# A change to a kernel

A Trainium2 kernel in Tile for eight cores. Each change is traced through the code before it is run; then its result is given, and at the end why.

## The inputs

From the reference program:

~~~python
kernel_name = 'mk_decoder_preln_d1_seqx_r4_c810b8'
~~~

The reference program's inputs, by name, type and shape, before any split over the cores:

~~~text
x: bfloat16 [4, 512, 512]
ctx_512: bfloat16 [4, 512, 128]
L0_attn_w_norm: bfloat16 [512]
L0_attn_W_in: bfloat16 [2576, 512]
L0_attn_w_conv: bfloat16 [1024, 1, 4]
L0_attn_dt_bias: bfloat16 [16]
L0_attn_A_log: bfloat16 [16]
L0_attn_W_h2i: bfloat16 [1024, 16]
L0_attn_W_out: bfloat16 [512, 1024]
L0_ffn_gate_w: bfloat16 [512, 16]
L0_ffn_expert_bias: bfloat16 [16]
L0_ffn_shared_gate_w: bfloat16 [512, 256]
L0_ffn_shared_up_w: bfloat16 [512, 256]
L0_ffn_shared_down_w: bfloat16 [256, 512]
L0_ffn_experts_gate_up: bfloat16 [16, 512, 512]
L0_ffn_experts_down: bfloat16 [16, 256, 512]
~~~

## The kernel

This version passes the check below. Parts that the changes do not touch are left out, as marked.

~~~python
import concourse.bass as bass
import concourse.tile as tile
from concourse import mybir
from concourse.dve_ops import TENSOR_MUL_SAT, TENSOR_SCALAR_MUL_SAT
from concourse.masks import make_identity
from concourse.replica_groups import get_cc_xor_peer_info
BF = mybir.dt.bfloat16
F32 = mybir.dt.float32
I32 = mybir.dt.int32
F16 = mybir.dt.float16
AF = mybir.ActivationFunctionType
OP = mybir.AluOpType
AX = mybir.AxisListType
GROUPS = [list(range(8))]
BIG = 3.0e38
LN_EPS = 1e-5
RMS_EPS = 1.1920929e-07
def input_shard_spec():
    return {
        "x": (("core_a", "core_b"), None, None),
        "ctx_512": (("core_a", "core_b"), None, None),
    }
def kernel(tc, ins, outs):
# ... lines 24 to 27 left out
    const = tc.alloc_tile_pool(name="const", bufs=1)
    def T(shape, dt, name):
        return const.tile(shape, dt, name=name)
    early = tc.alloc_tile_pool(name="early", bufs=1)
    def E(shape, dt, name):
        return early.tile(shape, dt, name=name)
# ... lines 34 to 84 left out
    NE = 9
    GU = T([128, NE + 1, 4, 512], BF, "GU")
    DN = T([128, NE + 1, 2, 512], BF, "DN")
# ... lines 88 to 90 left out
    def load_experts(lo, hi):
        for e in range(lo, hi):
            nc.sync.dma_start(out=GU[:, e, :, :], in_=ins["L0_ffn_experts_gate_up"][e, :, :].rearrange("(k p) f -> p k f", p=128))
            nc.sync.dma_start(out=DN[:, e, :, :], in_=ins["L0_ffn_experts_down"][e, :, :].rearrange("(k p) d -> p k d", p=128))
# ... lines 95 to 99 left out
    ident = T([128, 128], BF, "ident")
# ... lines 101 to 110 left out
    ones = T([128, 128], BF, "ones")
    nc.vector.memset(ones[:], 1.0)
    ci = T([1, 40], I32, "ci")
    for i, v in ((32, 1), (33, 256), (34, 4), (35, 2), (36, 768), (37, 260)):
        nc.vector.memset(ci[:, i : i + 1], v)
    cmin = T([1, 32], F32, "cmin")
# ... lines 117 to 175 left out
    KT = T([128, 4, 2, 512], BF, "KT")
    def evac(eng, out_ap, in_ap):
        if eng == "v":
            nc.vector.tensor_copy(out=out_ap, in_=in_ap)
        else:
            nc.scalar.copy(out=out_ap, in_=in_ap)
    ps1 = tc.alloc_tile_pool(name="ps1", bufs=1, space=bass.MemoryType.PSUM)
    def trp(shape, name="tr"):
        return ps1.tile(shape, BF, name=name, tag="tr", bufs=3)
    def mmp(shape, name="mm"):
        return ps1.tile(shape, F32, name=name, tag="mm", bufs=4)
# ... lines 187 to 221 left out
    pm = ps1.tile([128, 512], F32, name="pm", tag="pm", bufs=1)
    def xi(t):
        p = mmp([128, 512])
        for k in range(4):
            nc.tensor.matmul(p[:], lhsT=WxiT[:, k, t * 128 : (t + 1) * 128], rhs=xnT[:, k, :], start=(k == 0), stop=(k == 3))
        evac("v", xip[:, t, 4:516], p[:])
    def conv(t):
        pc = mmp([128, 512])
        for j in range(4):
            nc.tensor.matmul(pc[:], lhsT=diag[:, t * 4 + j, :], rhs=xip[:, t, 1 + j : 513 + j], start=(j == 0), stop=(j == 3))
        nc.scalar.activation(out=xs_i[:, t, :], in_=pc[:], func=AF.Silu)
    def mean(t):
        nc.tensor.matmul(pm[:], lhsT=selm[:, t, :, :].rearrange("p h n -> p (h n)"), rhs=xs_i[:, t, :], start=(t == 0), stop=(t == 3))
    def wz_T(q, eng):
        pt = trp([128, 4, 2, 128])
        for k in range(4):
            for r in range(2):
                nc.tensor.transpose(pt[:, k, r, :], Wz[:, 2 * q + r, k * 128 : (k + 1) * 128], ident[:])
        evac(eng, WzT[:, :, q * 256 : (q + 1) * 256].rearrange("p k (r c) -> p k r c", r=2), pt[:])
    zs = E([128, 8, 256], BF, "zs")
    def z_proj(q):
        p = mmp([128, 2, 256])
        for r in range(2):
            it = 2 * q + r
            for k in range(4):
                nc.tensor.matmul(
                    p[:, r, :], lhsT=WzT[:, k, it * 128 : (it + 1) * 128], rhs=xnT[:, k, bass.ds(s_pe * 256, 256)],
                    start=(k == 0), stop=(k == 3),
                )
        nc.scalar.activation(out=zs[:, 2 * q : 2 * q + 2, :], in_=p[:], func=AF.Silu)
    def wo_T(q, eng):
        pt = trp([128, 2, 4, 128])
        for r in range(2):
            it = 2 * q + r
            for t in range(4):
                nc.tensor.transpose(pt[:, r, t, :], Wo[:, t, it * 128 : (it + 1) * 128], ident[:])
        evac(eng, WoT[:, 2 * q : 2 * q + 2, :], pt[:].rearrange("p r t c -> p r (t c)"))
    def wh_T(hg, eng):
        pt = trp([8, 8, 128])
        for it in range(8):
            nc.tensor.transpose(pt[:, it, :], Wh[:, it, hg * 8 : (hg + 1) * 8], ident[:])
        evac(eng, WhT[:, hg, :], pt[:].rearrange("p t c -> p (t c)"))
    xi(0)
    xi(1)
# ... lines 266 to 275 left out
    nbo = E([128, 2], F32, "nbo")
    nc.vector.tensor_scalar(out=rso[:], in0=mvo[:, :, 1], scalar1=LN_EPS, scalar2=None, op0=OP.add)
    nc.gpsimd.tensor_tensor(out=rso[:], in0=rso[:], in1=nhalf[:, 0:2], op=OP.pow)
    ctxp = E([128, 4, 8, 32], BF, "ctxp")
# ... lines 280 to 282 left out
    ksq = E([128, 4, 128], F32, "ksq")
    nc.gpsimd.tensor_tensor(out=ksq[:], in0=ctx[:], in1=ctx[:], op=OP.mult)
    x1 = T([128, 2, 512], F32, "x1")
    qp = T([128, 2, 2, 4, 4, 32], BF, "qp")
    V = T([128, 4, 8, 17], BF, "V")
    nc.gpsimd.tensor_copy(out=V[:], in_=ctxp[:, :, :, 0:17])
    nc.gpsimd.tensor_scalar(out=gwf[:], in0=gw[:], scalar1=0.5, scalar2=None, op0=OP.mult)
    nc.gpsimd.tensor_scalar(out=ebf[:], in0=ebias[:], scalar1=0.5, scalar2=None, op0=OP.add)
    nc.gpsimd.affine_select(
        out=tri[:], in_=ones[:], pattern=[[1, 128]], compare_op=OP.is_ge, fill=0.0, base=0, channel_multiplier=-1
    )
    nc.gpsimd.iota(iot1[:], pattern=[[1, 16]], base=0, channel_multiplier=0, allow_small_or_imprecise_dtypes=True)
    nc.gpsimd.iota(iot2[:], pattern=[[1, 512]], base=1, channel_multiplier=0, allow_small_or_imprecise_dtypes=True)
    for a in sgs:
        nc.gpsimd.memset(a[:], 0.0)
# ... lines 298 to 304 left out
    dtB = E([128, 512], F32, "dtB")
    nc.vector.tensor_tensor(out=dtB[:], in0=dts[:], in1=pB[:], op=OP.mult)
    conv(3)
    nc.vector.scalar_tensor_tensor(out=nbo[:], in0=mvo[:, :, 0], scalar=-1.0, in1=rso[:], op0=OP.mult, op1=OP.mult)
    nc.vector.tensor_scalar(out=rso[:], in0=rso[:], scalar1=1.0, scalar2=None, op0=OP.add)
    xres = E([128, 2, 512], F32, "xres")
    for t in range(2):
        nc.scalar.activation(
            out=xres[:, t, :], in_=x_own[:, t, :], func=AF.Identity, scale=rso[:, t : t + 1], bias=nbo[:, t : t + 1]
        )
    for t in range(4):
        mean(t)
    u = E([128, 512], F32, "u")
    nc.vector.tensor_tensor(out=u[:], in0=dtB[:], in1=pm[:], op=OP.mult)
    hs = E([128, 512], F32, "hs")
    nc.vector.tensor_tensor_scan(out=hs[:], data0=dA[:], data1=u[:], initial=0.0, op0=OP.mult, op1=OP.add)
    pC = mmp([128, 512])
    for k in range(4):
# ... lines 323 to 325 left out
    hC = E([128, 512], BF, "hC")
    nc.vector.tensor_tensor(out=hC[:], in0=hs[:], in1=pC[:], op=OP.mult)
    wz_T(2, "v")
    py = mmp([8, 512])
    nc.tensor.matmul(py[:], lhsT=sely[:], rhs=hC[:], start=True, stop=True)
    yT = E([8, 512], BF, "yT")
    nc.vector.tensor_copy(out=yT[:], in_=py[:])
# ... lines 333 to 338 left out
    nc.sync.dma_start(out=seen[:], in_=yev[:, :, 0])
    load_experts(3, NE)
    z_proj(0)
    gsum = E([128, 16], F32, "gsum")
# ... lines 343 to 346 left out
    uns = T([1, 1], I32, "uns")
    nc.vector.tensor_reduce(out=gsum[:], in_=gwf[:].rearrange("p k e -> p e k"), axis=AX.X, op=OP.add)
    pg = mmp([128, 16])
    nc.tensor.matmul(pg[:], lhsT=onef[:], rhs=gsum[:], start=True, stop=True)
    nc.vector.tensor_copy(out=gcs[:], in_=pg[:])
    nc.vector.tensor_reduce(out=kn2[:], in_=ksq[:].rearrange("p t (h d) -> p t h d", d=16), axis=AX.X, op=OP.add)
    nc.vector.tensor_reduce(out=kmx[:], in_=kn2[:].rearrange("p t h -> p (t h)"), axis=AX.X, op=OP.max)
    wz_T(3, "v")
    z_proj(1)
    pk = mmp([1, 128])
    nc.tensor.transpose(pk[:], kmx[:], identf[:])
    nc.vector.tensor_reduce(out=kall[:], in_=pk[:], axis=AX.X, op=OP.max)
    nc.vector.tensor_scalar(out=uns[:], in0=kall[:], scalar1=(75.0 * 4.0) ** 2 / 512.0, scalar2=None, op0=OP.is_le)
    nc.vector.tensor_scalar(out=uns[:], in0=uns[:], scalar1=-1.0, scalar2=1.0, op0=OP.mult, op1=OP.add)
    wh_T(0, "v")
    wh_T(1, "v")
# ... lines 363 to 369 left out
    for q in range(4):
        p = mmp([128, 2, 256])
        for r in range(2):
            it = 2 * q + r
            for hg in range(2):
                nc.tensor.matmul(
                    p[:, r, :], lhsT=WhT[:, hg, it * 128 : (it + 1) * 128], rhs=yflat[:, bass.ds(base + hg * 512, 256)],
                    start=(hg == 0), stop=(hg == 1),
                )
        nc.vector.tensor_tensor(out=gT[:, 2 * q : 2 * q + 2, :], in0=p[:], in1=zs[:, 2 * q : 2 * q + 2, :], op=OP.mult)
        if q == 0:
            wo_T(2, "a")
        if q == 1:
            wo_T(3, "a")
    def keys():
        pt = trp([128, 2, 4, 128])
        for j in range(2):
            for kt in range(4):
                nc.tensor.transpose(pt[:, j, kt, :], ctxp[:, kt, 4 * j : 4 * j + 4, :].rearrange("p h c -> p (h c)"), ident[:])
        for r in range(4):
            evac("a", KT[32 * r : 32 * r + 32, r, :, :], pt[32 * r : 32 * r + 32].rearrange("p j t c -> p j (t c)"))
    qT = T([128, 2, 2, 4, 128], BF, "qT")
    st1 = T([128, 2, 6], F32, "st1")
    mv1 = T([128, 2, 2], F32, "mv1")
    rs1 = T([128, 2], F32, "rs1")
    def inv_std(rs, var, eps):
        nc.vector.tensor_scalar(out=rs, in0=var, scalar1=eps[0], scalar2=eps[1], op0=OP.mult, op1=OP.add)
        nc.gpsimd.tensor_tensor(out=rs, in0=rs, in1=nhalf[:, 0:1], op=OP.pow)
    def out_proj(t):
        po = mmp([128, 512])
        for it in range(8):
            nc.tensor.matmul(po[:], lhsT=gT[:, it, t * 128 : (t + 1) * 128], rhs=WoT[:, it, :], start=(it == 0), stop=(it == 7))
        nc.vector.tensor_tensor(out=x1[:, t, :], in0=po[:], in1=xres[:, t, :], op=OP.add)
    def queries(t):
        nc.vector.bn_stats(out=st1[:, t, :], in_=x1[:, t, :])
        nc.vector.bn_aggr(out=mv1[:, t, :], in_=st1[:, t, :])
        inv_std(rs1[:, t : t + 1], mv1[:, t, 1:2], (16.0, 16.0 * LN_EPS))
        for j in range(2):
            nc.vector.tensor_scalar(
                out=qp[:, t, j, :, :, 0:16].rearrange("p g r d -> p r g d"),
                in0=x1[:, t, j * 256 : (j + 1) * 256].rearrange("p (r g d) -> p r g d", r=4, g=4),
                scalar1=mv1[:, t, 0:1], scalar2=rs1[:, t : t + 1], op0=OP.subtract, op1=OP.mult,
            )
    def q_transposes(t, tp):
        for j in range(2):
            for g in range(4):
                nc.tensor.transpose(tp[:, j, g, :], qp[:, t, j, g, :, :].rearrange("p r c -> p (r c)"), ident[:])
        nc.vector.tensor_copy(out=qT[:, t, :, :, :], in_=tp[:])
    keys()
    out_proj(0)
    queries(0)
    out_proj(1)
    warm = E([128, 1], F32, "warm")
    nc.scalar.activation(out=warm[:], in_=zs[:, 7, 255:256], func=AF.Exp, scale=0.0)
    stage1.__exit__(None, None, None)
    engs = [mybir.EngineType.PE, mybir.EngineType.DVE, mybir.EngineType.Activation]
    on, k256, k4, k2, k768, k260 = nc.values_load_multi_w_load_instructions(
        ci[0:1, 32:38], engines=engs, min_val=1, max_val=768, skip_runtime_bounds_check_because="constants"
    )[1]
    unsafe = nc.values_load(uns[0:1, 0:1], min_val=0, max_val=1, skip_runtime_bounds_check_because="flag is 0 or 1")
    rmx = T([128, 2, 4, 4], F32, "rmx")
    ps1.release()
    early.release()
    ps2 = tc.alloc_tile_pool(name="ps2", bufs=1, space=bass.MemoryType.PSUM, reuse_waits="tile")
    x2 = T([128, 2, 512], F32, "x2")
    pp = tc.alloc_tile_pool(name="pp", bufs=1, reuse_waits="tile")
    def L(shape, dt, name):
        return pp.tile(shape, dt, name=name)
    GU2 = L([128, 16 - NE, 4, 512], BF, "GU2")
    DN2 = L([128, 16 - NE, 2, 512], BF, "DN2")
    for e in range(NE, 16):
        nc.sync.dma_start(out=GU2[:, e - NE, :, :], in_=ins["L0_ffn_experts_gate_up"][e, :, :].rearrange("(k p) f -> p k f", p=128))
        nc.sync.dma_start(out=DN2[:, e - NE, :, :], in_=ins["L0_ffn_experts_down"][e, :, :].rearrange("(k p) d -> p k d", p=128))
    W = [(GU, DN, e) if e < NE else (GU2, DN2, e - NE) for e in range(16)]
    st2 = L([128, 2, 8, 6], F32, "st2")
    mv2 = L([128, 2, 2], F32, "mv2")
    rs2 = L([128, 2], F32, "rs2")
    x2T = L([128, 2, 4, 128], F32, "x2T")
    hb = L([128, 2, 4, 128], BF, "hb")
    hT = L([128, 4, 256], BF, "hT")
    sco = L([128, 2, 16], F32, "sco")
    cen = L([128, 2, 16], F32, "cen")
    lgt = L([128, 2, 16], F32, "lgt")
# ... lines 453 to 455 left out
    i8f = L([128, 2, 8], F32, "i8f")
    oh = L([128, 2, 2, 16], F32, "oh")
    after = L([128, 2, 2, 16], F32, "after")
    sel = L([128, 2, 32], BF, "sel")
    comb = L([128, 2, 2, 16], F32, "comb")
    wsl = L([128, 2, 2], F32, "wsl")
    den = L([128, 2], F32, "den")
    def small(shape, name, dt=F32):
        return ps2.tile(shape, dt, name=name, tag="O", bufs=2)
    PTs, Os = {}, {}
    def scores(t, kv, gp):
        j, r = kv // 4, kv % 4
        S = ps2.tile([128, 4, 2, 128], F32, name="S", tag="S", bufs=3)
        for kt in range(4):
            nc.tensor.matmul(
                S[:, kt, :, :], lhsT=KT[:, r, j, kt * 128 : (kt + 1) * 128],
                rhs=qT[:, t, j, 2 * gp : 2 * gp + 2, :], start=True, stop=True,
            )
        PT = pp.tile([128, 4, 2, 128], BF, name="PT", tag="PT", bufs=3)
        nc.scalar.activation(out=PT[:], in_=S[:], func=AF.Exp)
        PTs[t, kv, gp] = PT
    def values(t, kv, gp):
        if gp == 0:
            Os[t, kv] = small([128, 96], "O")
        O, PT = Os[t, kv][:, 0:68].rearrange("p (g d) -> p g d", g=4), PTs.pop((t, kv, gp))
        for g in range(2):
            for kt in range(4):
                nc.tensor.matmul(
                    O[:, 2 * gp + g, :], lhsT=PT[:, kt, g, :], rhs=V[:, kt, kv, :], start=(kt == 0), stop=(kt == 3)
                )
        if gp == 0:
            return
        rd = pp.tile([128, 4, 1], F32, name="rd", tag="rd", bufs=2)
        nc.vector.reciprocal(out=rd[:], in_=O[:, :, 16:17])
        at = pp.tile([128, 4, 16], F32, name="at", tag="at", bufs=2)
        nc.vector.tensor_tensor(out=at[:], in0=O[:, :, 0:16], in1=rd[:].to_broadcast([128, 4, 16]), op=OP.mult)
        c = slice(kv * 64, (kv + 1) * 64)
        nc.vector.tensor_tensor(out=x2[:, t, c], in0=x1[:, t, c], in1=at[:].rearrange("p g d -> p (g d)"), op=OP.add)
        nc.vector.bn_stats(out=st2[:, t, kv, :], in_=x2[:, t, c])
        if kv % 2 and (t, kv) != (1, 7):
            flip(t, kv // 2, small([128, 128], "px"))
    def flip(t, k, px):
        nc.tensor.transpose(px[:], x2[:, t, k * 128 : (k + 1) * 128], identf[:])
        nc.vector.tensor_copy(out=x2T[:, t, k, :], in_=px[:])
    def logits(t, k, plg):
        nc.tensor.matmul(plg, lhsT=x2T[:, t, k, :], rhs=gwf[:, k, :], start=True, stop=True)
        if k == 0:
            nc.vector.tensor_copy(out=lgt[:, t, :], in_=plg)
        elif k < 3:
            nc.vector.tensor_tensor(out=lgt[:, t, :], in0=lgt[:, t, :], in1=plg, op=OP.add)
        else:
            nc.vector.tensor_tensor(out=cen[:, t, :], in0=plg, in1=cen[:, t, :], op=OP.subtract)
    def stats(t):
        nc.vector.bn_aggr(out=mv2[:, t, :], in_=st2[:, t, :, :].rearrange("p a b -> p (a b)"))
        inv_std(rs2[:, t : t + 1], mv2[:, t, 1:2], (1.0, LN_EPS))
        nc.vector.scalar_tensor_tensor(
            out=cen[:, t, :], in0=gcs[:], scalar=mv2[:, t, 0:1], in1=lgt[:, t, :], op0=OP.mult, op1=OP.subtract
        )
    def route(t, early=lambda: None):
        nc.scalar.activation(out=sco[:, t, :], in_=cen[:, t, :], func=AF.Tanh, scale=rs2[:, t : t + 1])
        early()
        nc.vector.scalar_tensor_tensor(
            out=bia[:, t, :], in0=sco[:, t, :], scalar=0.5, in1=ebf[:], op0=OP.mult, op1=OP.add
        )
        nc.vector.max(out=m8[:, t, :], in_=bia[:, t, :])
        nc.vector.max_index(out=i8[:, t, :], in_max=m8[:, t, :], in_values=bia[:, t, :])
        nc.vector.tensor_copy(out=i8f[:, t, 0:2], in_=i8[:, t, 0:2])
        nc.vector.tensor_tensor(
            out=oh[:, t, :, :], in0=iot1[:].unsqueeze(1).to_broadcast([128, 2, 16]),
            in1=i8f[:, t, 0:2].unsqueeze(2).to_broadcast([128, 2, 16]), op=OP.is_equal,
        )
        nc.vector.tensor_tensor(
            out=after[:, t, :, :], in0=iot1[:].unsqueeze(1).to_broadcast([128, 2, 16]),
            in1=i8f[:, t, 0:2].unsqueeze(2).to_broadcast([128, 2, 16]), op=OP.is_gt,
        )
        nc.vector.tensor_tensor(out=sel[:, t, 0:16], in0=oh[:, t, 0, :], in1=oh[:, t, 1, :], op=OP.add)
        nc.vector.tensor_tensor(out=sel[:, t, 16:32], in0=after[:, t, 0, :], in1=after[:, t, 1, :], op=OP.add)
    def normed(t):
        nc.vector.tensor_scalar(
            out=hb[:, t, :, :], in0=x2[:, t, :].rearrange("p (k d) -> p k d", k=4), scalar1=mv2[:, t, 0:1],
            scalar2=rs2[:, t : t + 1], op0=OP.subtract, op1=OP.mult,
        )
    def hidden(t, ph):
        for k in range(4):
            nc.tensor.transpose(ph[:, k, :], hb[:, t, k, :], ident[:])
        if t:
            nc.scalar.copy(out=hT[:, :, t * 128 : (t + 1) * 128], in_=ph)
        else:
            nc.vector.tensor_copy(out=hT[:, :, t * 128 : (t + 1) * 128], in_=ph)
    def weights(t):
        nc.vector.tensor_scalar(out=sco[:, t, :], in0=sco[:, t, :], scalar1=0.5, scalar2=0.5, op0=OP.mult, op1=OP.add)
        nc.vector.tensor_tensor(
            out=comb[:, t, :, :], in0=oh[:, t, :, :], in1=sco[:, t, :].unsqueeze(1).to_broadcast([128, 2, 16]), op=OP.mult
        )
        nc.vector.tensor_reduce(out=wsl[:, t, :], in_=comb[:, t, :, :], axis=AX.X, op=OP.add)
        nc.vector.tensor_tensor(out=den[:, t : t + 1], in0=wsl[:, t, 0:1], in1=wsl[:, t, 1:2], op=OP.add)
        nc.vector.tensor_scalar(out=den[:, t : t + 1], in0=den[:, t : t + 1], scalar1=1e-20, scalar2=None, op0=OP.add)
        nc.vector.reciprocal(out=den[:, t : t + 1], in_=den[:, t : t + 1])
        nc.vector.tensor_scalar(out=wsl[:, t, :], in0=wsl[:, t, :], scalar1=den[:, t : t + 1], scalar2=None, op0=OP.mult)
    def guard(t):
        with tc.If(unsafe):
            for j in range(2):
                for g in range(4):
                    for r in range(4):
                        pS = ps2.tile([128, 512], F32, name="pS", tag="S", bufs=3)
                        nc.tensor.matmul(pS[:], lhsT=qT[:, t, j, g, :], rhs=KT[:, r, j, :], start=True, stop=True)
                        nc.vector.tensor_reduce(out=rmx[:, j, g, r : r + 1], in_=pS[:], axis=AX.X, op=OP.max)
            nc.vector.tensor_scalar(
                out=qp[:, t, :, :, :, 16].rearrange("p b c d -> p (b c) d"), in0=rmx[:].rearrange("p b c d -> p (b c) d"),
                scalar1=-1.0, scalar2=None, op0=OP.mult,
            )
            q_transposes(t, small([128, 2, 4, 128], "tq", BF))
# ... lines 568 to 572 left out
    for i, unit in enumerate(units):
# ... lines 574 to 576 left out
        if i > 2:
            t, kv, gp = units[i - 3]
            if gp == 1 and kv % 2 and kv < 7:
                logits(t, kv // 2, Os[t, kv + 1][:, 72:88])
        if i:
            values(*units[i - 1])
        if i == 20:
            stats(0)
            logits(0, 3, small([128, 16], "plg")[:])
            route(0)
            normed(0)
            hidden(0, small([128, 4, 128], "ph", BF)[:])
            weights(0)
    values(*units[-1])
    ps2.release()
    ps3 = tc.alloc_tile_pool(name="ps3", bufs=1, space=bass.MemoryType.PSUM, reuse_waits="tile")
    YY = ps3.tile([128, 4, 256], F32, name="YY", tag="YY", bufs=1)
    B = [ps3.tile([128, 2, 256], F32, name="B%d" % i, tag="B%d" % i, bufs=1) for i in range(6)]
    Bf = [b[:].rearrange("p a b -> p (a b)") for b in B]
    YYf = YY[:].rearrange("p a b -> p (a b)")
    xs2 = L([128, 4, 768], BF, "xs2")
    xg = [L([128, 4, 256], BF, "xg%d" % i) for i in range(8)]
    YT = L([128, 4, 768], BF, "YT")
    P = L([128, 2, 512], BF, "P")
    P1 = L([128, 2, 512], BF, "P1")
    PW = L([128, 2, 512], BF, "PW")
    prod = L([128, 2, 2, 16], F32, "prod")
    pj = L([128, 2, 2], F32, "pj")
    aS = L([128, 2, 256], BF, "aS")
    nc.gpsimd.memset(xs2[:, :, 512:514], 0.0)
    engs = [mybir.EngineType.PE, mybir.EngineType.DVE, mybir.EngineType.Activation]
    Q = xg[5][:].rearrange("p a b -> p (a b)").rearrange("p (t b s) -> p t b s", t=2, b=4)
    Yb = [xg[b][:].rearrange("p a b -> p (a b)")[:, 0:512] for b in range(4)]
    mine = xg[4][:].rearrange("p a b -> p (a b)").rearrange("p (t d) -> p t d", t=2)
    sp = [nc.tensor.shape_register(e) for e in range(16)]
    sa = [nc.scalar.shape_register(e) for e in range(32)]
    sv = [nc.vector.shape_register(e) for e in range(32)]
    aTs = [L([128, 2, 256], BF, "aT%d" % i) for i in range(3)]
    s_x, s_up, s_silu, s_mul, s_down, s_put, s_q, s_qe, s_yt, s_ye, s_yv, s_acc, s_mine = [
        tc.alloc_semaphore("s_" + n)
        for n in ("x", "up", "silu", "mul", "down", "put", "q", "qe", "yt", "ye", "yv", "acc", "mine")
    ]
    def pattern(eng, regs, e, rows):
        eng.move_shape(regs, [[(on, cnt[e]), r, (on, on), (on, on)] for r in rows])
    def copy(out, in_):
        return nc.vector.custom_op(TENSOR_SCALAR_MUL_SAT, out=out, in0=in_, s0=1.0, s1=1.0, imm2=BIG)
    def fetch(e):
        r = sv[4 * (e % 7) : 4 * (e % 7) + 4]
        pattern(nc.vector, r, e, [(k768, k4), (k256, k4), (k260, k2), (k256, k2)])
        if e >= 8:
            nc.vector.wait_ge(s_up, e - 7)
        copy(xg[e % 8][:].shape_from_register(r[1]), xs2[:, :, bass.ds(off_v[e], 256)].shape_from_register(r[0])).then_inc(s_x, 1)
    def up_bank(e):
        return (4, 2, 0)[e % 3]
    def up(e):
        nc.tensor.wait_ge(s_x, e + 1)
        if e >= 3:
            nc.tensor.wait_ge(s_mul, e - 2)
        for m in range(4):
            for k in range(4):
                i = nc.tensor.matmul(
                    B[up_bank(e) + m // 2][:, m % 2, :].shape_from_register(sp[e]),
                    lhsT=W[e][0][:, W[e][2], k, m * 128 : (m + 1) * 128],
                    rhs=xg[e % 8][:, k, :].shape_from_register(sp[e]), start=(k == 0), stop=(k == 3),
                )
        i.then_inc(s_up, 1)
    def act(e):
        sg = sgs[e % 3][:, :, 0:256]
        pattern(nc.scalar, [sa[2 * e], sa[2 * e + 1]], e, [(k256, k2), (k260, k2)])
        nc.scalar.wait_ge(s_up, e + 1)
        nc.scalar.activation(
            out=sg.shape_from_register(sa[2 * e + 1]), in_=B[up_bank(e)][:].shape_from_register(sa[2 * e]), func=AF.Silu
        ).then_inc(s_silu, 1)
    def mul(e):
        r = sv[4 * (e % 7) : 4 * (e % 7) + 4]
        nc.vector.wait_ge(s_silu, e + 1)
        if e >= 3:
            nc.vector.wait_ge(s_down, e - 2)
        nc.vector.custom_op(
            TENSOR_MUL_SAT, out=aTs[e % 3][:].shape_from_register(r[3]), in0=B[up_bank(e) + 1][:].shape_from_register(r[3]),
            in1=sgs[e % 3][:, :, 0:256].shape_from_register(r[2]), s0=BIG, s1=-BIG,
        ).then_inc(s_mul, 1)
    def halves(e):
        if e < 14:
            return [YY[:, m, :] for m in range(4)]
        return [B[up_bank(e - 1) + m // 2][:, m % 2, :] for m in range(4)]
    def down(e):
        Y = halves(e)
        nc.tensor.wait_ge(s_mul, e + 1)
        if 0 < e < 14:
            nc.tensor.wait_ge(s_put, e)
        for m in range(4):
            for k in range(2):
                i = nc.tensor.matmul(
                    Y[m].shape_from_register(sp[e]), lhsT=W[e][1][:, W[e][2], k, m * 128 : (m + 1) * 128],
                    rhs=aTs[e % 3][:, k, :].shape_from_register(sp[e]), start=(k == 0), stop=(k == 1),
                )
        i.then_inc(s_down, 1)
    def place(e):
        r = sv[4 * (e % 7) : 4 * (e % 7) + 4]
        nc.vector.wait_ge(s_down, e + 1)
        if e < 14:
            copy(YT[:, :, bass.ds(off_v[e], 256)].shape_from_register(r[0]), YY[:].shape_from_register(r[1])).then_inc(s_put, 1)
            return
        if e == 14:
            for q in (14, 15):
                pattern(nc.vector, sv[28 + 2 * (q - 14) : 30 + 2 * (q - 14)], q, [(k768, k2), (k256, k2)])
        h = sv[28 + 2 * (e - 14) : 30 + 2 * (e - 14)]
        for a in range(2):
            i = copy(
                YT[:, 2 * a : 2 * a + 2, bass.ds(off_v[e], 256)].shape_from_register(h[0]),
                B[up_bank(e - 1) + a][:].shape_from_register(h[1]),
            )
        i.then_inc(s_put, 1)
    sh = L([128, 2, 256], BF, "sh")
    accS = x2T[:].rearrange("p t k c -> p t (k c)")
    def shared(t, m):
        for k in range(4):
            nc.tensor.matmul(
                YY[:, m, t * 128 : (t + 1) * 128], lhsT=GU[:, NE, k, m * 128 : (m + 1) * 128],
                rhs=hT[:, k, t * 128 : (t + 1) * 128], start=(k == 0), stop=(k == 3),
            )
    with tc.manual_schedule(engines=set(engs)):
        stats(1)
        flip(1, 3, B[0][:, 0, 0:128])
        shared(0, 0)
        shared(0, 1)
        logits(1, 3, Bf[1][:, 0:16])
        shared(0, 2)
        shared(0, 3)
        route(1, lambda: normed(1))
        hidden(1, Bf[2][:, 0:256].bitcast(BF).rearrange("p (k c) -> p k c", k=4))
        nc.scalar.activation(out=sh[:, 0, 0:1], in_=ident[:, 0:1], func=AF.Silu)
        pos = Bf[0][:, 0:32].rearrange("p (t e) -> p t e", t=2)
        cn = Bf[1][0:1, 0:32]
        for t in range(2):
            nc.tensor.matmul(pos[:, t, :], lhsT=tri[:], rhs=sel[:, t, 0:16], start=True, stop=False)
            if t:
                nc.tensor.matmul(pos[:, t, :], lhsT=ones[:], rhs=sel[:, 0, 0:16], start=False, stop=False)
            for t2 in range(2):
                nc.tensor.matmul(pos[:, t, :], lhsT=ones[:], rhs=sel[:, t2, 16:32], start=False, stop=(t2 == 1))
        for t in range(2):
            nc.tensor.matmul(cn, lhsT=ones[:, 0:1], rhs=sel[:, t, :], start=(t == 0), stop=(t == 1))
        for m in range(4):
            shared(1, m)
        nc.scalar.activation(out=sh[:], in_=YY[:, 0:2, :], func=AF.Silu)
        nc.vector.tensor_tensor(out=prod[:], in0=oh[:], in1=pos.unsqueeze(2).to_broadcast([128, 2, 2, 16]), op=OP.mult)
        nc.vector.tensor_reduce(
            out=pj[:].rearrange("p t j -> p (t j)"), in_=prod[:].rearrange("p t j e -> p (t j) e"), axis=AX.X, op=OP.add
        )
        nc.vector.tensor_tensor(out=ci[:, 0:32], in0=cn, in1=cmin[:], op=OP.max)
        for t in range(2):
            for j in range(2):
                nc.vector.tensor_scalar(
                    out=(P, P1)[j][:, t, :], in0=iot2[:], scalar1=pj[:, t, j : j + 1], scalar2=None, op0=OP.is_equal
                )
            nc.vector.tensor_tensor(out=P[:, t, :], in0=P[:, t, :], in1=P1[:, t, :], op=OP.add)
        nc.vector.tensor_tensor(out=aS[:], in0=YY[:, 2:4, :], in1=sh[:], op=OP.mult)
        weights(1)
        for t in range(2):
            for j in range(2):
                nc.gpsimd.tensor_scalar(
                    out=(PW, P1)[j][:, t, :], in0=iot2[:], scalar1=pj[:, t, j : j + 1], scalar2=wsl[:, t, j : j + 1],
                    op0=OP.is_equal, op1=OP.mult,
                )
            nc.gpsimd.tensor_tensor(out=PW[:, t, :], in0=PW[:, t, :], in1=P1[:, t, :], op=OP.add)
        vals = nc.values_load_multi_w_load_instructions(
            ci[0:1, 0:32], engines=engs, min_val=0, max_val=512, skip_runtime_bounds_check_because="counts and offsets"
        )[1]
        cnt, off_v = vals[0:16], vals[16:32]
        for e in range(16):
            pattern(nc.tensor, [sp[e]], e, [(on, on)])
        for t in range(2):
            for k in range(4):
                nc.tensor.matmul(Bf[2 + k], lhsT=hb[:, t, k, :], rhs=P[:, t, :], start=(t == 0), stop=(t == 1))
        for k in range(4):
            evac("va"[k % 2], xs2[:, k, 0:512], Bf[2 + k])
        for t in range(2):
            for k in range(2):
                nc.tensor.matmul(
                    Bf[t], lhsT=aS[:, k, t * 128 : (t + 1) * 128], rhs=DN[:, NE, k, :], start=(k == 0), stop=(k == 1)
                )
            nc.scalar.copy(out=accS[:, t, :], in_=Bf[t])
            nc.gpsimd.tensor_tensor(out=x2[:, t, :], in0=x2[:, t, :], in1=accS[:, t, :], op=OP.add)
        done = {
            (s_x, 16): [xs2], (s_up, 16): [], (s_silu, 16): [], (s_mul, 16): list(sgs),
            (s_down, 16): aTs + [GU, DN, GU2, DN2], (s_put, 16): [YT], (s_q, 1): [PW, ident], (s_qe, 1): [], (s_yt, 4): [],
            (s_ye, 2): [], (s_yv, 2): [], (s_acc, 2): [], (s_mine, 2): B + [YY, x2] + xg,
        }
        with tc.tile_critical(name="experts", done=done):
            nc.tensor.keepalive_nop([nc.tensor.lower_ap(w[:]) for w in (GU, DN, GU2, DN2)])
            for e in range(3):
                fetch(e)
            up(0)
            act(0)
            up(1)
            act(1)
            mul(0)
            fetch(3)
            mul(1)
            for e in range(16):
                if e + 2 < 16:
                    up(e + 2)
                down(e)
                if e + 4 < 16:
                    fetch(e + 4)
                if e + 2 < 16:
                    act(e + 2)
                place(e)
                if e + 2 < 16:
                    mul(e + 2)
            qb = Bf[4].bitcast(BF).rearrange("p (t b s) -> p t b s", t=2, b=4)
            for t in range(2):
                for b in range(4):
                    i = nc.tensor.transpose(qb[:, t, b, :], PW[:, t, b * 128 : (b + 1) * 128], ident[:])
            i.then_inc(s_q, 1)
            nc.scalar.wait_ge(s_q, 1)
            nc.scalar.copy(out=Q, in_=qb).then_inc(s_qe, 1)
            nc.tensor.wait_ge(s_put, 14)
            acc = [YYf[:, t * 512 : t * 512 + 512] for t in range(2)]
            nc.tensor.wait_ge(s_put, 16)
            for b in range(4):
                yb = (Bf[5], Bf[2], Bf[3], Bf[0])[b].bitcast(BF).rearrange("p (k s) -> p k s", k=8)
                for k in range(4):
                    i = nc.tensor.transpose(yb[:, k, :], YT[:, k, b * 128 : (b + 1) * 128], ident[:])
                i.then_inc(s_yt, 1)
                eng = (nc.vector, nc.scalar)[b % 2]
                eng.wait_ge(s_yt, b + 1)
                ybf = yb[:, 0:4, :].rearrange("p k s -> p (k s)")
                if b % 2:
                    nc.scalar.copy(out=Yb[b], in_=ybf).then_inc(s_ye, 1)
                else:
                    nc.vector.tensor_copy(out=Yb[b], in_=ybf).then_inc(s_yv, 1)
            nc.tensor.wait_ge(s_qe, 1)
            for t in range(2):
                for b in range(4):
                    if not t:
                        nc.tensor.wait_ge((s_yv, s_ye)[b % 2], b // 2 + 1)
                    i = nc.tensor.matmul(acc[t], lhsT=Q[:, t, b, :], rhs=Yb[b], start=(b == 0), stop=(b == 3))
                i.then_inc(s_acc, 1)
                nc.vector.wait_ge(s_acc, t + 1)
                nc.vector.tensor_tensor(out=mine[:, t, :], in0=acc[t], in1=x2[:, t, :], op=OP.add).then_inc(s_mine, 1)
    every = L([128, 8, 1024], BF, "every")
    minef = mine.rearrange("p t d -> p (t d)")
    order = (1, 2, 4, 5, 6, 3, 7)
    with tc.collective(replica_groups=GROUPS, shared_outs=[every[:]], sems=7) as cc:
        for arm in tc.SwitchCoreId([mybir.EngineType.Pool]):
            me = arm.logical % 8
            if me:
# ... lines 826 to 829 left out
                )
            else:
                cc.wait_entry_barrier(synchronizes=[])
                for r in order:
# ... lines 834 to 836 left out
    with tc.If(pid_sp == 0):
        nc.sync.dma_start(out=of[:, 0, :, :], in_=mine)
        for r in order:
            nc.sync.dma_start(out=of[:, r, :, :], in_=every[:, r, :].rearrange("p (t d) -> p t d", t=2))
    ps3.release()
    pp.release()
    const.release()
~~~

## The check

Each version is built for the chip and then run in the instruction-level simulator with its race detector on. The run must end, and the outputs must be finite and agree with the reference within bounds. A version can fail by a data race, a semaphore race, a deadlock, NaN or inf, wrong values, a read of memory that it has not written, or a refusal by the build. The simulator fills memory that was never written with NaN and refuses most reads of bytes that still belong to an earlier tile. Tile gives a tile its slot at its first write; tiles of one tag take their slots in the order in which the code first writes them, while other ready work may be reordered; a deadlock over slots is found when the kernel is built.

## Change 1, to the kernel above

~~~diff
--- before.py
+++ after.py
@@ -543,15 +543,21 @@
         else:
             nc.vector.tensor_copy(out=hT[:, :, t * 128 : (t + 1) * 128], in_=ph)
     def weights(t):
-        nc.vector.tensor_scalar(out=sco[:, t, :], in0=sco[:, t, :], scalar1=0.5, scalar2=0.5, op0=OP.mult, op1=OP.add)
-        nc.vector.tensor_tensor(
-            out=comb[:, t, :, :], in0=oh[:, t, :, :], in1=sco[:, t, :].unsqueeze(1).to_broadcast([128, 2, 16]), op=OP.mult
-        )
-        nc.vector.tensor_reduce(out=wsl[:, t, :], in_=comb[:, t, :, :], axis=AX.X, op=OP.add)
-        nc.vector.tensor_tensor(out=den[:, t : t + 1], in0=wsl[:, t, 0:1], in1=wsl[:, t, 1:2], op=OP.add)
-        nc.vector.tensor_scalar(out=den[:, t : t + 1], in0=den[:, t : t + 1], scalar1=1e-20, scalar2=None, op0=OP.add)
-        nc.vector.reciprocal(out=den[:, t : t + 1], in_=den[:, t : t + 1])
-        nc.vector.tensor_scalar(out=wsl[:, t, :], in0=wsl[:, t, :], scalar1=den[:, t : t + 1], scalar2=None, op0=OP.mult)
+        d, w = den[:, t : t + 1], wsl[:, t, :]
+        return [
+            lambda: nc.vector.tensor_scalar(
+                out=sco[:, t, :], in0=sco[:, t, :], scalar1=0.5, scalar2=0.5, op0=OP.mult, op1=OP.add
+            ),
+            lambda: nc.vector.tensor_tensor(
+                out=comb[:, t, :, :], in0=oh[:, t, :, :], in1=sco[:, t, :].unsqueeze(1).to_broadcast([128, 2, 16]), op=OP.mult
+            ),
+            lambda: nc.vector.tensor_reduce(out=w, in_=comb[:, t, :, :], axis=AX.X, op=OP.add),
+            lambda: nc.vector.scalar_tensor_tensor(
+                out=d, in0=wsl[:, t, 0:1], scalar=1e-20, in1=wsl[:, t, 1:2], op0=OP.add, op1=OP.add
+            ),
+            lambda: nc.vector.reciprocal(out=d, in_=d),
+            lambda: nc.vector.tensor_scalar(out=w, in0=w, scalar1=d, scalar2=None, op0=OP.mult),
+        ]
     def guard(t):
         with tc.If(unsafe):
             for j in range(2):
@@ -586,14 +592,15 @@
             route(0)
             normed(0)
             hidden(0, small([128, 4, 128], "ph", BF)[:])
-            weights(0)
+            for f in weights(0):
+                f()
     values(*units[-1])
     ps2.release()
     ps3 = tc.alloc_tile_pool(name="ps3", bufs=1, space=bass.MemoryType.PSUM, reuse_waits="tile")
-    YY = ps3.tile([128, 4, 256], F32, name="YY", tag="YY", bufs=1)
-    B = [ps3.tile([128, 2, 256], F32, name="B%d" % i, tag="B%d" % i, bufs=1) for i in range(6)]
+    YY = [ps3.tile([128, 4, 256], F32, name="YY%d" % i, tag="YY%d" % i, bufs=1) for i in range(2)]
+    B = [ps3.tile([128, 2, 256], F32, name="B%d" % i, tag="B%d" % i, bufs=1) for i in range(4)]
     Bf = [b[:].rearrange("p a b -> p (a b)") for b in B]
-    YYf = YY[:].rearrange("p a b -> p (a b)")
+    YYf = [y[:].rearrange("p a b -> p (a b)") for y in YY]
     xs2 = L([128, 4, 768], BF, "xs2")
     xg = [L([128, 4, 256], BF, "xg%d" % i) for i in range(8)]
     YT = L([128, 4, 768], BF, "YT")
@@ -627,12 +634,12 @@
             nc.vector.wait_ge(s_up, e - 7)
         copy(xg[e % 8][:].shape_from_register(r[1]), xs2[:, :, bass.ds(off_v[e], 256)].shape_from_register(r[0])).then_inc(s_x, 1)
     def up_bank(e):
-        return (4, 2, 0)[e % 3]
+        return (2, 0)[e % 2]
     def up(e):
         nc.tensor.wait_ge(s_x, e + 1)
-        if e >= 3:
-            nc.tensor.wait_ge(s_mul, e - 2)
         for m in range(4):
+            if e >= 2 and m % 2 == 0:
+                nc.tensor.wait_ge((s_silu, s_mul)[m // 2], e - 1)
             for k in range(4):
                 i = nc.tensor.matmul(
                     B[up_bank(e) + m // 2][:, m % 2, :].shape_from_register(sp[e]),
@@ -656,15 +663,11 @@
             TENSOR_MUL_SAT, out=aTs[e % 3][:].shape_from_register(r[3]), in0=B[up_bank(e) + 1][:].shape_from_register(r[3]),
             in1=sgs[e % 3][:, :, 0:256].shape_from_register(r[2]), s0=BIG, s1=-BIG,
         ).then_inc(s_mul, 1)
-    def halves(e):
-        if e < 14:
-            return [YY[:, m, :] for m in range(4)]
-        return [B[up_bank(e - 1) + m // 2][:, m % 2, :] for m in range(4)]
     def down(e):
-        Y = halves(e)
+        Y = [YY[e % 2][:, m, :] for m in range(4)]
         nc.tensor.wait_ge(s_mul, e + 1)
-        if 0 < e < 14:
-            nc.tensor.wait_ge(s_put, e)
+        if e >= 2:
+            nc.tensor.wait_ge(s_put, e - 1)
         for m in range(4):
             for k in range(2):
                 i = nc.tensor.matmul(
@@ -675,28 +678,27 @@
     def place(e):
         r = sv[4 * (e % 7) : 4 * (e % 7) + 4]
         nc.vector.wait_ge(s_down, e + 1)
-        if e < 14:
-            copy(YT[:, :, bass.ds(off_v[e], 256)].shape_from_register(r[0]), YY[:].shape_from_register(r[1])).then_inc(s_put, 1)
-            return
-        if e == 14:
-            for q in (14, 15):
-                pattern(nc.vector, sv[28 + 2 * (q - 14) : 30 + 2 * (q - 14)], q, [(k768, k2), (k256, k2)])
-        h = sv[28 + 2 * (e - 14) : 30 + 2 * (e - 14)]
-        for a in range(2):
-            i = copy(
-                YT[:, 2 * a : 2 * a + 2, bass.ds(off_v[e], 256)].shape_from_register(h[0]),
-                B[up_bank(e - 1) + a][:].shape_from_register(h[1]),
-            )
-        i.then_inc(s_put, 1)
+        if e:
+            nc.vector.wait_ge(s_put, e)
+        copy(YT[:, :, bass.ds(off_v[e], 256)].shape_from_register(r[0]), YY[e % 2][:].shape_from_register(r[1])).then_inc(s_put, 1)
     sh = L([128, 2, 256], BF, "sh")
     accS = x2T[:].rearrange("p t k c -> p t (k c)")
     def shared(t, m):
         for k in range(4):
             nc.tensor.matmul(
-                YY[:, m, t * 128 : (t + 1) * 128], lhsT=GU[:, NE, k, m * 128 : (m + 1) * 128],
+                YY[0][:, m, t * 128 : (t + 1) * 128], lhsT=GU[:, NE, k, m * 128 : (m + 1) * 128],
                 rhs=hT[:, k, t * 128 : (t + 1) * 128], start=(k == 0), stop=(k == 3),
             )
+    def warm_up(n, bank, wide=None):
+        for _ in range(n):
+            if wide is None:
+                nc.tensor.matmul(bank[:, 0, 0:128], lhsT=ident[:], rhs=ones[:], start=True, stop=True)
+            else:
+                nc.tensor.matmul(
+                    bank[:].rearrange("p a b -> p (a b)"), lhsT=ident[:], rhs=wide[:, 0, 0:512], start=True, stop=True
+                )
     with tc.manual_schedule(engines=set(engs)):
+        warm_up(10, B[3])
         stats(1)
         flip(1, 3, B[0][:, 0, 0:128])
         shared(0, 0)
@@ -705,7 +707,11 @@
         shared(0, 2)
         shared(0, 3)
         route(1, lambda: normed(1))
+        steps = weights(1)
+        steps[0]()
+        steps[1]()
         hidden(1, Bf[2][:, 0:256].bitcast(BF).rearrange("p (k c) -> p k c", k=4))
+        warm_up(5, B[3])
         nc.scalar.activation(out=sh[:, 0, 0:1], in_=ident[:, 0:1], func=AF.Silu)
         pos = Bf[0][:, 0:32].rearrange("p (t e) -> p t e", t=2)
         cn = Bf[1][0:1, 0:32]
@@ -719,20 +725,23 @@
             nc.tensor.matmul(cn, lhsT=ones[:, 0:1], rhs=sel[:, t, :], start=(t == 0), stop=(t == 1))
         for m in range(4):
             shared(1, m)
-        nc.scalar.activation(out=sh[:], in_=YY[:, 0:2, :], func=AF.Silu)
+        nc.scalar.activation(out=sh[:], in_=YY[0][:, 0:2, :], func=AF.Silu)
         nc.vector.tensor_tensor(out=prod[:], in0=oh[:], in1=pos.unsqueeze(2).to_broadcast([128, 2, 2, 16]), op=OP.mult)
         nc.vector.tensor_reduce(
             out=pj[:].rearrange("p t j -> p (t j)"), in_=prod[:].rearrange("p t j e -> p (t j) e"), axis=AX.X, op=OP.add
         )
-        nc.vector.tensor_tensor(out=ci[:, 0:32], in0=cn, in1=cmin[:], op=OP.max)
         for t in range(2):
             for j in range(2):
                 nc.vector.tensor_scalar(
                     out=(P, P1)[j][:, t, :], in0=iot2[:], scalar1=pj[:, t, j : j + 1], scalar2=None, op0=OP.is_equal
                 )
+                if t == 0 or j == 0:
+                    steps[2 + 2 * t + j]()
             nc.vector.tensor_tensor(out=P[:, t, :], in0=P[:, t, :], in1=P1[:, t, :], op=OP.add)
-        nc.vector.tensor_tensor(out=aS[:], in0=YY[:, 2:4, :], in1=sh[:], op=OP.mult)
-        weights(1)
+            if t == 0:
+                nc.vector.tensor_tensor(out=ci[:, 0:32], in0=cn, in1=cmin[:], op=OP.max)
+        steps[5]()
+        nc.vector.tensor_tensor(out=aS[:], in0=YY[0][:, 2:4, :], in1=sh[:], op=OP.mult)
         for t in range(2):
             for j in range(2):
                 nc.gpsimd.tensor_scalar(
@@ -740,31 +749,33 @@
                     op0=OP.is_equal, op1=OP.mult,
                 )
             nc.gpsimd.tensor_tensor(out=PW[:, t, :], in0=PW[:, t, :], in1=P1[:, t, :], op=OP.add)
+        X = [YYf[1][:, 0:512], YYf[1][:, 512:1024], Bf[2], Bf[3]]
+        for t in range(2):
+            for k in range(4):
+                nc.tensor.matmul(X[k], lhsT=hb[:, t, k, :], rhs=P[:, t, :], start=(t == 0), stop=(t == 1))
+        for k in range(4):
+            evac("va"[k % 2], xs2[:, k, 0:512], X[k])
+        for t in range(2):
+            for k in range(2):
+                nc.tensor.matmul(
+                    Bf[t], lhsT=aS[:, k, t * 128 : (t + 1) * 128], rhs=DN[:, NE, k, :], start=(k == 0), stop=(k == 1)
+                )
+            nc.scalar.copy(out=accS[:, t, :], in_=Bf[t])
+            nc.gpsimd.tensor_tensor(out=x2[:, t, :], in0=x2[:, t, :], in1=accS[:, t, :], op=OP.add)
         vals = nc.values_load_multi_w_load_instructions(
             ci[0:1, 0:32], engines=engs, min_val=0, max_val=512, skip_runtime_bounds_check_because="counts and offsets"
         )[1]
         cnt, off_v = vals[0:16], vals[16:32]
         for e in range(16):
             pattern(nc.tensor, [sp[e]], e, [(on, on)])
-        for t in range(2):
-            for k in range(4):
-                nc.tensor.matmul(Bf[2 + k], lhsT=hb[:, t, k, :], rhs=P[:, t, :], start=(t == 0), stop=(t == 1))
-        for k in range(4):
-            evac("va"[k % 2], xs2[:, k, 0:512], Bf[2 + k])
-        for t in range(2):
-            for k in range(2):
-                nc.tensor.matmul(
-                    Bf[t], lhsT=aS[:, k, t * 128 : (t + 1) * 128], rhs=DN[:, NE, k, :], start=(k == 0), stop=(k == 1)
-                )
-            nc.scalar.copy(out=accS[:, t, :], in_=Bf[t])
-            nc.gpsimd.tensor_tensor(out=x2[:, t, :], in0=x2[:, t, :], in1=accS[:, t, :], op=OP.add)
         done = {
             (s_x, 16): [xs2], (s_up, 16): [], (s_silu, 16): [], (s_mul, 16): list(sgs),
-            (s_down, 16): aTs + [GU, DN, GU2, DN2], (s_put, 16): [YT], (s_q, 1): [PW, ident], (s_qe, 1): [], (s_yt, 4): [],
-            (s_ye, 2): [], (s_yv, 2): [], (s_acc, 2): [], (s_mine, 2): B + [YY, x2] + xg,
+            (s_down, 16): aTs + [GU, DN, GU2, DN2], (s_put, 16): [YT], (s_q, 1): [PW, ident, ones], (s_qe, 1): [], (s_yt, 4): [],
+            (s_ye, 2): [], (s_yv, 2): [], (s_acc, 2): [], (s_mine, 2): B + YY + [x2] + xg,
         }
         with tc.tile_critical(name="experts", done=done):
-            nc.tensor.keepalive_nop([nc.tensor.lower_ap(w[:]) for w in (GU, DN, GU2, DN2)])
+            for w in (GU, DN, GU2, DN2):
+                nc.tensor.matmul(YY[0][:, 0, 0:128], lhsT=w[:, 0, 0, 0:128], rhs=ones[:], start=True, stop=True)
             for e in range(3):
                 fetch(e)
             up(0)
@@ -777,26 +788,31 @@
             for e in range(16):
                 if e + 2 < 16:
                     up(e + 2)
+                if e >= 14:
+                    warm_up(2, B[0], xs2)
                 down(e)
+                if e == 13:
+                    qb = Bf[2].bitcast(BF).rearrange("p (t b s) -> p t b s", t=2, b=4)
+                    nc.tensor.wait_ge(s_silu, 15)
+                    for t in range(2):
+                        for b in range(4):
+                            i = nc.tensor.transpose(qb[:, t, b, :], PW[:, t, b * 128 : (b + 1) * 128], ident[:])
+                    i.then_inc(s_q, 1)
                 if e + 4 < 16:
                     fetch(e + 4)
                 if e + 2 < 16:
                     act(e + 2)
+                if e == 13:
+                    nc.scalar.wait_ge(s_q, 1)
+                    nc.scalar.copy(out=Q, in_=qb).then_inc(s_qe, 1)
                 place(e)
                 if e + 2 < 16:
                     mul(e + 2)
-            qb = Bf[4].bitcast(BF).rearrange("p (t b s) -> p t b s", t=2, b=4)
-            for t in range(2):
-                for b in range(4):
-                    i = nc.tensor.transpose(qb[:, t, b, :], PW[:, t, b * 128 : (b + 1) * 128], ident[:])
-            i.then_inc(s_q, 1)
-            nc.scalar.wait_ge(s_q, 1)
-            nc.scalar.copy(out=Q, in_=qb).then_inc(s_qe, 1)
-            nc.tensor.wait_ge(s_put, 14)
-            acc = [YYf[:, t * 512 : t * 512 + 512] for t in range(2)]
+            warm_up(2, B[0], xs2)
+            acc = Bf[0:2]
             nc.tensor.wait_ge(s_put, 16)
             for b in range(4):
-                yb = (Bf[5], Bf[2], Bf[3], Bf[0])[b].bitcast(BF).rearrange("p (k s) -> p k s", k=8)
+                yb = (Bf[3], YYf[0][:, 0:512], YYf[0][:, 512:1024], YYf[1][:, 0:512])[b].bitcast(BF).rearrange("p (k s) -> p k s", k=8)
                 for k in range(4):
                     i = nc.tensor.transpose(yb[:, k, :], YT[:, k, b * 128 : (b + 1) * 128], ident[:])
                 i.then_inc(s_yt, 1)
~~~

### Trace

1. Hunks in order.
   - `weights` becomes a list of six lambdas over `sco`, `comb`, `wsl`, `den`. Two adds merge into one `scalar_tensor_tensor`.
   - `for f in weights(0): f()`.
   - PSUM in ps3: `YY` becomes two tiles of [128,4,256] F32, `B` shrinks from 6 to 4, and `YYf` becomes a list.
   - `up_bank` cycles over two pairs. `up` waits on `s_silu` at m=0 and `s_mul` at m=2.
   - `down` writes `YY[e % 2]` and waits `s_put >= e-1`. `halves` is removed.
   - `place` has one form, with a DVE wait `s_put >= e`.
   - `shared` uses `YY[0]`, and `warm_up` is new.
   - In the manual schedule: `warm_up(10, B[3])`, split `steps`, `warm_up(5, B[3])`, the `ci` max moved, `X` partly in `YY[1]`, and the value load moved later.
   - `done`: `ones` added, `YY` as a list. `keepalive_nop` becomes four matmuls into `YY[0]`.
   - In the loop: `warm_up(2, B[0], xs2)` for e>=14, and the PW transposes and Q copy at e==13. After the loop: another warm-up, `acc = Bf[0:2]`, new `yb` banks.

2. PSUM space. Each YY is 4*256*4 = 4096 bytes, two banks, so the pair takes 4. Each B is 2*256*4 = 2048 bytes, one bank, so `B` takes 4. The total is 8 of 8, as the old 2 + 6 was.

3. `weights(1)` order. Does every lambda run once, in order? `steps[0]` and `steps[1]` come after `route(1)`, whose `bia` reads the unscaled `sco`. In the P loop, `2 + 2*t + j` gives 2 (t=0,j=0), 3 (t=0,j=1) and 4 (t=1,j=0), and then `steps[5]()` follows. `t` is a parameter of `weights`, so the loop's own `t` does not rebind it. The merged add gives (w0 + 1e-20) + w1, the same to rounding. `wsl` is finished before the gpsimd `PW` instructions are traced. `P1` is rewritten by gpsimd after the DVE add reads it, in traced order, and Tile orders that pair.

4. `ci` and the values. `cn` is read by the max after t=0 of the loop. `values_load_multi_w_load_instructions` comes later, and `pattern(...)` with `cnt` comes later still. No moved matmul uses `cnt`. `X[0]` and `X[1]` are the two banks of `YY[1]`, first written there. `X[2]`, `X[3]` are B[2], B[3], whose earlier readers (`hT`'s copy of Bf[2]) are tracked by Tile outside the critical section.

5. The opening matmuls of the critical section write `YY[0][:, 0, 0:128]`, last read by the `sh` activation. Operands are bf16, K=128, output 128 columns. `down(0)` later overwrites on the same engine, where MATMULs start and complete in order according to the Trainium skill's "TensorE: Matmul & The Clock Gate". Each w is also named by `up`/`down` with static slices. How the builder gathers entry waits is not printed; nothing rests on it here.

6. Up banks by hand. up(0) uses B[2],B[3]; up(1) uses B[0],B[1]; up(2) uses B[2],B[3] again.
   - up(2), m=0 waits `s_silu >= 1`: act(0) has read B[2]. m=2 waits `s_mul >= 1`: mul(0) has read B[3].
   - up(9): `s_silu >= 8` is act(7) on B[0]; `s_mul >= 8` is mul(7) on B[1].
   - up(15): `s_silu >= 14` is act(13), `s_mul >= 14` is mul(13).
   Does act(e) overwrite `sgs[e % 3]` too early? It waits `s_up >= e+1`, and up(e) waited for mul(e-2), which is later than mul(e-3).

7. Down banks. down(2) writes YY[0] and waits `s_put >= 1`, place(0). down(9) waits 8, place(7). down(15) waits 14, place(13). `nc.vector.wait_ge(s_put, e)` orders the YT writes of consecutive experts. Register rows: place(14) uses sv[0:4], set by fetch(14) in trip 10, after place(7). place(15) uses sv[4:8], set in trip 11.

8. Could it deadlock? In trip e, PE needs mul(e) for `up(e + 2)`. DVE issues mul(e) at the end of trip e-2, behind place(e-2), which needs down(e-2), already issued by PE. In trip 13, the transposes wait `s_silu >= 15`, act(14), issued in trip 12 and dependent on up(14). ACT then waits `s_q >= 1` after act(15), which needs only up(15), issued earlier. No cycle appears.

9. Trip 13's `qb = Bf[2]`. B[2] last held expert 14's gate half, and act(14) is its reader, covered by `wait_ge(s_silu, 15)`. `Q` is xg[5], last read by up(13), earlier on PE than `s_q`.

10. Trip 14. Who still reads B[0] when `warm_up(2, B[0], xs2)` starts? up(15), issued in trip 13, wrote B[0] as expert 15's gate half, since `up_bank(15)` is (2,0)[1] = 0. Its reader is act(15): `in_=B[up_bank(e)][:]`, which takes `s_silu` from 15 to 16. PE's waits from up(15) on are:
    - down(13): `s_mul >= 14`, `s_put >= 12`.
    - transposes: `s_silu >= 15`, which act(14) meets.
    - trip 14: no `up`, then the warm-up with no wait at all.
    `down(14)`'s own `s_mul >= 15` comes behind the warm-up, and it names mul(14), not act(15).

11. Is there an indirect order? act(15) waits on PE (`s_up >= 16`), but nothing after it is awaited by PE before the warm-up. The Q copy's `s_qe` is awaited only after the loop. So two whole-bank writes (`wide[:, 0, 0:512]`, 512 fp32 columns) are unordered with ACT's read of B[0]. The Trainium skill's "PSUM — Partial Sum Buffer" calls a TensorE write beside a ScalarE read of one bank and quadrant a collision. If the warm-up lands first, expert 15's gate is also replaced by xs2 values.

12. Trip 15's warm-up follows down(14), which awaited only `s_mul >= 15`, so the same hole remains. The third warm-up follows down(15) with `s_mul >= 16`; mul(15) waited `s_silu >= 16`, so that one is ordered.

13. The tail. acc in B[0],B[1] follows `s_put >= 16`, hence mul(15) and place(15). The `yb` banks (B[3], YY[0], YY[0], YY[1]) have had their readers finish by then. `xs2[:, 0, 0:512]` is written in full by the evac with k=0.

14. Weighing. Space, registers, counters and the two-deep banks hold. The unordered PE write against act(15)'s read is missing its edge on every schedule, so a race detector should report it. Wrong expert 15 values would be only a consequence. The forecast is a data race on B[0] at e=14.

Verdict before the run: it fails with a data race (chance of passing: 4 in 100).

### Result

The version failed with a data race.

~~~text
concourse.bass_interp.WorkerRaceCondition: Worker process crashed during simulation: 1 (exit code 1), 2 (exit code 1), 3 (exit code 1), 4 (exit code 1), 5 (exit code 1), 6 (exit code 1), 7 (exit code 1), 8 (exit code 1)
Worker 1 raised bass_rust.PsumBankConflict: PSUM bank conflict (core 0): PE WRITE(B0_1657) and the earlier Activation READ(B0_1657) both use PSUM bank 4, partitions 0-31, and nothing orders them: the earlier instruction is Activation instruction #97 and engine PE is only synchronized with Activation instructions through #96. Two engines may not access one 2048-byte PSUM bank within the same 32-partition quadrant at the same time, reads included and whether or not their bytes overlap (here partitions 0-127 on Activation and 0-127 on PE): the bank is one single-ported RAM per partition and the h [cut]
Prior Instruction I-2510 : ACT Activation wait:S[s_up]>=16 out=[dt.bfloat16@sg0_191_set:[[520, 128], [260, 2], [1, 256]]$shape31] in=[dt.float32@B0_1657_set:[[512, 128], [1, 512]]$shape30, 0, 1, 0] func=ActivationFunctionType.Silu  update:S[s_silu]++1 layer=timed_kernel
Current Instruction I-2519 :  PE Matmult out=[dt.float32@B0_1657_set:[[512, 128], [1, 512]]] in=[dt.bfloat16@xs2_1661_set:[[3072, 128], [1, 512]], dt.bfloat16@ident_158_set:[[128, 128], [1, 128]]] start_tensor_calc=True stop_tensor_calc=True tile_size=(128, 128) tile_position=(0, 0)  layer=timed_kernel
Prior Instruction Traceback:
File "kernel.py", line 804, in kernel
act(e + 2)
File "kernel.py", line 654, in act
nc.scalar.activation(
Current I
~~~

## Trying a fix

Steps 10 and 11 found this fault. The current PE Matmult writing B0_1657 from xs2_1661 is trip 14's warm-up; the prior Activation with `s_up>=16` is act(15). PE is synchronized only through #96, not #97. The warm-up needs `s_silu >= 16`.

~~~diff
--- before.py
+++ after.py
@@ -790,4 +790,5 @@
                     up(e + 2)
                 if e >= 14:
+                    nc.tensor.wait_ge(s_silu, 16)
                     warm_up(2, B[0], xs2)
                 down(e)
~~~

The sixteenth count of s_silu comes from act(15), so both whole-bank writes of trip 14 follow its read of B[0]; trip 15 repeats a met wait. No deadlock arises: act(15) is issued in trip 13 and needs up(15), already issued on PE, and `s_q` is awaited on ACT only after it. No count or space total changes. The remaining risk is a fault later in the tail that the stop at this race hid. Chance of passing: 90 in 100.

The patched version passed the check.

The run confirms that with the wait on act(15) the warm-ups of trips 14 and 15 and the tail behind them pass; the patched version was not run on a chip. The patch cures the fault and keeps every warm-up. It gives up the overlap of trip 14's warm-up with `act(15)`. The wait repeated in trip 15 adds no order, being already met.

## Why change 1 failed

The rule that decides the case, in the Trainium skill's "PSUM — Partial Sum Buffer", is that two engines may not access one bank and quadrant together. Before the change, in the loop over the experts PE wrote a B bank again only behind an `s_mul` wait, in `up` or in `down` of experts 14 and 15, and `mul` itself waits for `act`. On a chip, a PE write beside a ScalarE read of a bank is a collision with wrong data; this was not run on one.

The trace in hindsight. The forecast was right. Step 10 decided it, by listing PE's waits between `up(15)` and the warm-up, and step 11 ruled out an indirect order. A statement in step 12 is false: `down(14)` "awaited only `s_mul >= 15`". It also awaits `s_put >= 13`, from `if e >= 2`. That is `place(12)`, which does not cover `act(15)`, so the hole in trip 15 stands; the first run stopped before showing it. Step 5 left the entry waits open, and the results do not settle how the builder gathers them. The patched version keeps the warm-ups of trips 14 and 15, each behind `s_silu >= 16`.

To carry over. When dummy matmuls are added to keep TensorE busy, find the last reader of the bank they write and check that a wait already passed on PE covers that reader, especially in trips where the usual guarded write is no longer issued.
